# A change to a kernel

A Trainium2 kernel in raw Bass. Each change is traced through the code before it is run; then its result is given, and at the end why.

## The inputs

From the reference program:

~~~python
kernel_name = 'mk_xattn_ffn_d1_seqx_r4_293de5'
~~~

The reference program's inputs, by name, type and shape:

~~~text
x: float32 [2, 512, 512]
ctx_2048: float32 [2, 1024, 512]
L0_xattn_Wq: float32 [512, 512]
L0_xattn_bq: float32 [512]
L0_xattn_Wkv: float32 [512, 1024]
L0_xattn_bkv: float32 [1024]
L0_xattn_Wp: float32 [512, 512]
L0_xattn_bp: float32 [512]
L0_ffn_Wg: float32 [8, 512, 512]
L0_ffn_Wu: float32 [8, 512, 512]
L0_ffn_Wd: float32 [8, 512, 512]
L0_ffn_Wr: float32 [512, 8]
L0_ffn_temperature: float32 [1]
~~~

## The kernel

This version passes the check below. Parts that the changes do not touch are left out, as marked.

~~~python
import concourse.bass as bass
from concourse import mybir
from contextlib import ExitStack
import numpy as np
F32, F16, BF16 = mybir.dt.float32, mybir.dt.float16, mybir.dt.bfloat16
I16, I32 = mybir.dt.int16, mybir.dt.int32
ALU = mybir.AluOpType
ACT = mybir.ActivationFunctionType
AX = mybir.AxisListType
# ... lines 10 to 16 stand in the diff
QT, KT = T // P, S // P
SG = S // 512
WS = 64.0
PS = 2.0 ** 14
Q_BANKS = (4, 5, 7, 3)
# ... lines 22 to 28 left out
class Steps:
    def __init__(self, engine, sem, base=0, passed=None):
        self.engine, self.sem, self.base, self.n, self.passed = engine, sem, base, 0, passed
    def mark(self, instruction):
        self.n += 1
        instruction.then_inc(self.sem, 1)
    def link(self, instruction):
        self.mark(instruction)
        self.engine.wait_ge(self.sem, self.base + self.n)
        if self.passed:
            self.passed()
def before(k, n):
    return max(k - n, 0) if isinstance(k, int) else k - n
def xattn_moe(nc, A_x, A_ctx, A_wq, A_bq, A_wkv, A_bkv, A_wp, A_bp, A_wg, A_wu, A_wd, A_wr, A_temp, out):
# ... lines 43 to 49 left out
    with ctx:
        def sb(name, shape, dt=F32):
            return ctx.enter_context(nc.sbuf_tensor(name, shape, dt))
        def sem(name):
            return ctx.enter_context(nc.semaphore(name))
# ... lines 55 to 57 left out
        spare = sb("spare", [P, 12288])
        work = sb("work", [P, 13824])
        resid = sb("resid", [P, QT, D])
        values_region = sb("values_region", [P, KT * D // 2])
        def view(region, at, words, dt, pattern=None, **dims):
            v = region[:, at:at + words]
            if dt != F32:
                v = v.bitcast(dt)
            return v.rearrange(pattern, **dims) if pattern else v
# ... lines 67 to 69 left out
        tok_T = view(token_region, 0, DK * T, F16, "p (k t) -> p k t", k=2 * DK)
        wkv_raw = view(token_region, 0, DK * 2 * D, F32, "p (c n) -> p c n", c=DK)
        wkv_hl = view(query_region, 0, DK * 2 * D, F16, "p (l c n) -> p l c n", l=2, c=DK)
        v_T = view(spare, 0, DK * S, F32, "p (m k) -> p m k", m=DK)
        wq_hl = view(spare, 8192, 2048, F16, "p (l c n) -> p l c n", l=2, c=DK)
        wp_raw = view(spare, 10240, 2048, F32, "p (c n) -> p c n", c=DK)
        ctx_T = view(work, 0, 8192, F16, "p (g s k t) -> p g s k t", g=SG, s=DK, k=2 * DK)
        ctx_raw = view(work, 8192, 2048, F32, "p (s d) -> p s d", s=DK)
        wq_raw = view(work, 8192, 2048, F32, "p (c n) -> p c n", c=DK)
        ctx_hl = view(work, 10240, 2048, F16, "p (s l d) -> p s l d", s=DK, l=2)
        bias_raw = view(work, 12288, 1024, F32, "p (n d) -> p n d", n=2)
        bias_hi = view(work, 13312, 512, F16, "p (n d) -> p n d", n=2)
        k_cut = [view(values_region, 512 * n, 512, F16, "p (h r d) -> p h r d", h=H, r=2) for n in range(2)]
# ... lines 83 to 85 left out
        x_hl = view(values_region, 3072, 512, F16, "p (l d) -> p l d", l=2)
        bp_all = view(values_region, 3584, 512, F32)
        q_cut = [view(work, 12288 + 512 * n, 512, F16, "p (h r d) -> p h r d", h=H, r=2) for n in range(2)]
        q_i16 = [view(work, 13312 + 256 * n, 256, I16, "p (h d) -> p h d", h=H) for n in range(2)]
# ... lines 90 to 96 stand in the diff
        att_T = view(work, 9216, 512, F16, "p (k t) -> p k t", k=2 * DK)
        q_now = view(work, 9728, 512, F16, "p (h q) -> p h q", h=H // 2)
        wp_hl = view(work, 10240, 2048, F16, "p (l c n) -> p l c n", l=2, c=DK)
        x1 = view(work, 12288, 512, F32)
        x1_norm = view(work, 12800, 512, F32)
        x1_hl = view(work, 13312, 512, F16, "p (l d) -> p l d", l=2)
        g_gt, g_eq = (view(work, 10240 + 512 * n, 512, F32, "p (t a b) -> p t a b", t=QT, a=E) for n in range(2))
        tok_w = view(work, 11264, QT * E * 5 // 2, BF16, "p (t e c) -> p t e c", t=QT, e=E)
        slot = view(work, 11424, QT * E, F32, "p (t e) -> p t e", t=QT)
        mask = view(work, 11488, QT * E // 2, BF16, "p (t e) -> p t e", t=QT)
        w_raw = [view(spare, 2048 * m, 2048, F32, "p (c n) -> p c n", c=DK) for m in range(3)]
        w_hl = [[view(region, at + 2048 * m, 2048, F16, "p (l c n) -> p l c n", l=2, c=DK) for m in range(3)]
                for region, at in ((spare, 6144), (keys_region, 0))]
        y_out = view(keys_region, 6144, 2048, F32, "p (s d) -> p s d", s=DK)
        hid_T = [view(query_region, 2048 * c, 2048, F16, "p (l f t) -> p l f t", l=2, f=DK) for c in range(2)]
        x_sel_T = [view(work, 2048 * c, 2048, F16, "p (s k t) -> p s k t", s=DK, k=2 * DK) for c in range(2)]
        x_sel = [view(work, 4096 + 2048 * c, 2048, F16, "p (s n) -> p s n", s=DK) for c in range(2)]
# ... lines 114 to 123 left out
        wr_hl = sb("wr_hl", [P, 2, DK, E], F16)
        temp = sb("temp", [P, 1])
        r_temp = sb("r_temp", [P, 1])
# ... lines 127 to 138 left out
        ln255 = sb("ln255", [P, 1])
        s_part = sb("s_part", [P, 2, 3])
        s_max = sb("s_max", [P, 2])
        exp_bias = sb("exp_bias", [P, 2])
# ... lines 143 to 149 stand in the diff
            sb(n, [P, QT, E]) for n in ("g_inh", "g_dist", "g_w", "g_zone", "g_fb", "g_tmp", "g_rank"))
        lower_tri = sb("lower_tri", [P, E, E])
        g_sum, g_none, g_has = (sb(n, [P, QT]) for n in ("g_sum", "g_none", "g_has"))
        g_count = sb("g_count", [P, E])
# ... lines 154 to 156 left out
        slot_row = sb("slot_row", [P, HALF], F16)
# ... lines 158 to 162 left out
        psum = ctx.enter_context(nc.psum_tensor("psum", [P, 8, 512], F32))
        def bank(b):
            return psum[:, b, :]
# ... lines 166 to 168 left out
        dve_step, act_step, pool_step = sem("dve_step"), sem("act_step"), sem("pool_step")
        dve_passed, pe_passed = sem("dve_passed"), sem("pe_passed")
# ... lines 171 to 181 left out
        wq_hi, wq_ready, wp_hi, wp_ready = (
            sem(n) for n in ("wq_hi", "wq_ready", "wp_hi", "wp_ready"))
        q_full = sem("q_full")
        q_out, q_cut_ready, qT_in = ([sem(f"{n}{b}") for b in range(2)] for n in ("q_out", "q_cut_ready", "qT_in"))
        scores_full, max_ready, exp_done = sem("scores_full"), sem("max_ready"), sem("exp_done")
        probs_ready, pv_done = sem("probs_ready"), sem("pv_done")
        probsT_in = [sem(f"probsT_in{b}") for b in range(4)]
# ... lines 189 to 196 stand in the diff
        mask_ready, count_full, n_ready = sem("mask_ready"), sem("count_full"), sem("n_ready")
        w_in = [sem(f"w_in{m}") for m in range(3)]
        w_hi = [sem(f"w_hi{m}") for m in range(3)]
        w_ready = [sem(f"w_ready{m}") for m in range(3)]
# ... lines 201 to 209 left out
        stored, sp_passed = sem("stored"), sem("sp_passed")
        block = ctx.enter_context(nc.Block())
        @block.sync
        def _(sp):
            def passed():
                sp.sem_inc(sp_passed, 1)
            def load_ctx(g):
                sp.dma_start(ctx_raw, ctx_g[bass.ds(g, 1)].rearrange("a p s d -> (a p) s d")).then_inc(ctx_in, 16)
# ... lines 218 to 236 left out
            def transpose_x(j):
                sp.wait_ge(x_cut, j + 1)
                passed()
                sp.dma_start_transpose(tok_T[:, :, bass.ds(j * P, P)], x_hl.rearrange("p l d -> p (l d)")).then_inc(xT_in, 16)
# ... lines 241 to 245 left out
            with nc.allow_non_contiguous_dma("small constants"):
                sp.dma_start(bp_all, A_bp.partition_broadcast(P)).then_inc(small_in, 16)
                sp.dma_start(temp[:, :], A_temp.partition_broadcast(P)).then_inc(small_in, 16)
                sp.dma_start(wr_raw[:, :, :], A_wr.rearrange("(c p) e -> p c e", p=P)).then_inc(small_in, 16)
            for n in range(2):
                half = slice(n * QT // 2, (n + 1) * QT // 2)
                sp.dma_start(resid[:, half, :], x_t[:, half, :]).then_inc(x_in[n], 16)
# ... lines 253 to 286 left out
            def transpose_attention(j):
                sp.wait_ge(att_cut, j + 1)
                passed()
                sp.dma_start_transpose(att_T, att_hl.rearrange("p l d -> p (l d)")).then_inc(attT_in, 16)
            def store_rows(j):
# ... lines 292 to 294 left out
                sp.dma_start_transpose(tok_T[:, :, bass.ds(j * P, P)], rows).then_inc(x1T_in, 16)
                sp.dma_start(x1_rows[bass.ds(j * P, P), :], rows).then_inc(rows_stored, 16)
                sp.dma_start(out_rows[bass.ds(j * P, P), :], x1).then_inc(stored, 16)
            def transpose_tile(i, first, after_rows):
                for h in range(H):
                    u = H * i + h
                    sp.wait_ge(probs_ready, u + 1)
                    passed()
# ... lines 303 to 309 stand in the diff
                    if h == 2 and after_rows:
                        store_rows(i - 2)
                    if h == 3 and not first:
                        transpose_attention(i - 1)
# ... lines 314 to 344 left out
            sp.wait_ge(stored, 16 * QT)
        @block.gpsimd
        def _(pool):
            def passed():
                pool.sem_inc(pool_passed, 1)
# ... lines 350 to 355 left out
            pool.sem_inc(const_ready, 2)
# ... lines 357 to 359 left out
            nc.gpsimd.iota(token[:, 0, :], pattern=[[P, QT]], base=0, channel_multiplier=1).then_inc(tri_ready, 1)
            nc.gpsimd.iota(token[:, 1, :], pattern=[[P, QT]], base=0, channel_multiplier=0).then_inc(tri_ready, 1)
            nc.gpsimd.iota(token[:, 2, :], pattern=[[0, QT]], base=0, channel_multiplier=1).then_inc(tri_ready, 1)
            own.link(nc.gpsimd.memset(scratch[:, :], 1.0))
            own.link(nc.gpsimd.tensor_copy(ones[:, :], scratch[:, :]))
            own.link(nc.gpsimd.affine_select(out=scratch[:, :], in_=scratch[:, :], compare_op=ALU.is_gt, fill=0.0,
                                             base=0, pattern=[[1, P]], channel_multiplier=-1))
            nc.gpsimd.tensor_copy(earlier[:, :], scratch[:, :]).then_inc(tri_ready, 1)
            own.link(nc.gpsimd.memset(lower_tri[:, :, :], 1.0))
            nc.gpsimd.affine_select(out=lower_tri[:, :, :], in_=lower_tri[:, :, :], compare_op=ALU.is_gt, fill=0.0,
                                    base=0, pattern=[[1, E], [-1, E]], channel_multiplier=0).then_inc(tri_ready, 1)
# ... lines 371 to 385 left out
            def x_low(j):
                pool.wait_ge(x_hi, j + 1)
                nc.gpsimd.tensor_tensor(x_hl[:, 1, :], x_norm, x_hl[:, 0, :], ALU.subtract).then_inc(x_cut, 1)
                nc.gpsimd.tensor_tensor(row(j), row(j), bp_all, ALU.add).then_inc(x_biased, 1)
# ... lines 390 to 394 left out
            pool.sem_inc(ln_ready, 1)
# ... lines 396 to 400 left out
            def queries_now(i, second):
                pairs = slice(DK * second, DK * second + DK)
                nc.gpsimd.tensor_copy(q_now[:, pairs, :], q_int[:, pairs, bass.ds(i * P, P)]).then_inc(q_now_ready, 1)
            norm_steps = 15
            def attention_lo(j):
                pool.wait_ge(att_hi, j + 1)
                nc.gpsimd.tensor_tensor(att_hl[:, 1, :], att, att_hl[:, 0, :], ALU.subtract).then_inc(att_cut, 1)
            def normalise(j):
                pool.wait_ge(x1_stats, j + 1)
# ... lines 410 to 413 left out
                nc.gpsimd.tensor_scalar(x1_norm, x1, ln1_mv[:, 0:1], ln1_y[:, :], ALU.subtract, ALU.mult).then_inc(x1_normed, 1)
                assert own.n == norm_steps
                pool.wait_ge(x1_hi, j + 1)
                nc.gpsimd.tensor_tensor(x1_hl[:, 1, :], x1_norm, x1_hl[:, 0, :], ALU.subtract).then_inc(x1_cut, 1)
            def next_queries(i, second):
                pool.wait_ge(scores_full, 3 * H * (i - 1) + 3 * (H // 2) * (1 + second))
# ... lines 420 to 425 left out
            own.base, own.n = own.base + own.n, 0
            pool.wait_ge(wp_hi, DK)
            for c in range(DK):
                own.link(nc.gpsimd.tensor_scalar(wp_raw[:, c, :], wp_raw[:, c, :], v_fold[:, c:c + 1], None, ALU.mult))
                nc.gpsimd.tensor_tensor(wp_hl[:, 1, c, :], wp_raw[:, c, :], wp_hl[:, 0, c, :], ALU.subtract).then_inc(wp_ready, 1)
# ... lines 431 to 433 left out
            norm_base = own.base + own.n
            with pool.Fori(0, QT - 2) as j:
                next_queries(j + 1, 1)
                attention_lo(j)
                next_queries(j + 2, 0)
                normalise(j)
# ... lines 440 to 446 stand in the diff
                pool.wait_ge(selT_in[par], 64 * i)
                passed()
                for t in range(DK):
                    nc.gpsimd.indirect_dma_start(
                        x_sel[par][:, t, :], None, x1_rows, bass.IndirectOffsetOnAxis(ap=slot_tok[par][:, t:t + 1], axis=0)
                    ).then_inc(gathered[par][t], 16)
            def scatter(i, par):
                k = 2 * i + par
                for t in range(DK):
# ... lines 456 to 458 left out
                    nc.gpsimd.indirect_dma_start(
                        out_rows, bass.IndirectOffsetOnAxis(ap=slot_tok[par][:, t:t + 1], axis=0), y_out[:, t, :], None,
                        compute_op=ALU.add).then_inc(y_added[t], 16)
# ... lines 462 to 476 left out
            pool.wait_ge(stored, 16 * QT)
# ... lines 478 to 482 left out
        def _(act):
# ... lines 484 to 487 left out
            def wkv_high(n):
                act.wait_ge(wkv_in[n], 16)
                part = slice(n * D, (n + 1) * D)
                nc.scalar.activation(wkv_hl[:, 0, :, part], wkv_raw[:, :, part], ACT.Copy, scale=WS).then_inc(wkv_hi, 1)
# ... lines 492 to 494 left out
            nc.scalar.activation(bias_hl[0:1, :, :], bias_raw[0:1, :, :], ACT.Copy, scale=WS).then_inc(bias_cut, 1)
            wkv_high(0)
            nc.scalar.activation(bias_hi[32:33, :, :], bias_raw[32:33, :, :], ACT.Copy, scale=WS).then_inc(bias_cut, 1)
            wkv_high(1)
            act.wait_ge(small_in, 64)
            def key_group(g, following):
                for t in range(DK):
# ... lines 502 to 506 left out
                    nc.scalar.activation(v_T[:, t, bass.ds(g * 512, 512)], bank(2 + b), ACT.Identity,
                                         bias=bv_col[:, t:t + 1], scale=1.0 / WS).then_inc(v_out[b], 1)
# ... lines 509 to 518 left out
            nc.scalar.activation(wq_hl[:, 0], wq_raw, ACT.Copy, scale=WS).then_inc(wq_hi, 1)
# ... lines 520 to 522 left out
            with act.Fori(0, QT // 2) as i:
                nc.scalar.activation(v_i16[:, bass.ds(i, 1), :].rearrange("p a k -> p (a k)"),
                                     v_T[:, bass.ds(i, 1), :].rearrange("p a k -> p (a k)"), ACT.Copy,
                                     scale=v_rstep[:, bass.ds(i, 1)]).then_inc(v_rounded, 1)
                nc.scalar.activation(wp_hl[:, 0, bass.ds(i, 1), :].rearrange("p a n -> p (a n)"),
                                     wp_raw[:, bass.ds(i, 1), :].rearrange("p a n -> p (a n)"), ACT.Copy,
                                     scale=v_fold[:, bass.ds(i, 1)]).then_inc(wp_hi, 1)
                for b in range(2):
                    act.wait_ge(q_out[b], i + 1)
                    act.wait_ge(qT_in[b], 16 * i)
                    nc.scalar.activation(q_cut[b], q_i16[b].unsqueeze(2).to_broadcast([P, H, 2, HD]), ACT.Copy
                                         ).then_inc(q_cut_ready[b], 1)
            def cut_weights(k, par, m):
# ... lines 536 to 542 stand in the diff
                act.wait_ge(x1T_in, 16 * j)
                act.wait_ge(rows_stored, 16 * j)
                nc.scalar.activation(x1_hl[:, 0, :], x1_norm, ACT.Copy).then_inc(x1_hi, 1)
            def attention_tile(i, first, after_rows):
                for h in range(H):
                    u = H * i + h
                    act.wait_ge(max_ready, u + 1)
                    nc.scalar.activation(exp_bias[:, h % 2:h % 2 + 1], s_max[:, h % 2:h % 2 + 1], ACT.Identity,
                                         bias=ln255[:, :], scale=q_step_now[:, 1, h:h + 1]).then_inc(act_step, 1)
                    act.wait_ge(act_step, u + 1)
                    if not first or h >= 2:
                        act.wait_ge(probs_ready, u - 1)
                    for part, (b, n, at) in enumerate(((6, 1, 1536), (3 * (h % 2), 3, 0))):
                        nc.scalar.activation(
                            p_int[h % 2][:, at:at + n * 512].rearrange("p (b k) -> p b k", b=n),
                            psum[:, b:b + n, :], ACT.Exp, bias=exp_bias[:, h % 2:h % 2 + 1],
                            scale=q_step_now[:, 0, h:h + 1], accum_out=p_part[:, h, part:part + 1]).then_inc(exp_done, 1)
                    if h == 1 and after_rows:
                        cut_rows(i - 2)
                    if h == 3 and not first:
                        cut_attention(i - 1)
            attention_tile(0, True, False)
# ... lines 565 to 578 stand in the diff
                k = 2 * i + par
                def hidden_hi(f):
                    act.wait_ge(hidden_ready[f % 2], 2 * k + f // 2 + 1)
                    nc.scalar.activation(hid_T[par][:, 0, f, :], hidden[f % 2], ACT.Copy).then_inc(hid_hi, 1)
                for f in range(DK):
                    act.wait_ge(gate_full, DK * k + f + 1)
                    act.wait_ge(hidden_ready[f % 2], 2 * k + f // 2)
                    nc.scalar.activation(tanh_g[f % 2], bank(f % 2), ACT.Tanh, scale=0.5 / WS).then_inc(tanh_ready, 1)
                    if f:
                        hidden_hi(f - 1)
                    if following and f in (1, 2):
                        cut_weights(k + 1, 1 - par, f - 1)
                hidden_hi(DK - 1)
                if following:
                    cut_weights(k + 1, 1 - par, 2)
# ... lines 594 to 614 left out
        def _(dve):
            own = Steps(dve, dve_step)
            def heads(v):
                return v.rearrange("p (h d) -> p h d", h=H)
            def each(v):
                return v.unsqueeze(2).to_broadcast([P, H, HD])
            def ctx_low(g):
                dve.wait_ge(ctx_hi, g + 1)
                nc.vector.tensor_tensor(ctx_hl[:, :, 1, :], ctx_raw, ctx_hl[:, :, 0, :], ALU.subtract).then_inc(ctx_cut, 1)
            def wkv_low(n):
                part = slice(n * D, (n + 1) * D)
                dve.wait_ge(wkv_hi, n + 1)
                nc.vector.scalar_tensor_tensor(wkv_hl[:, 1, :, part], wkv_raw[:, :, part], WS, wkv_hl[:, 0, :, part],
                                               ALU.mult, ALU.subtract).then_inc(wkv_ready, 1)
# ... lines 629 to 631 left out
            nc.vector.scalar_tensor_tensor(bias_hl[32:33, :, :], bias_raw[32:33, :, :], WS, bias_hi[32:33, :, :],
                                           ALU.mult, ALU.subtract).then_inc(bias_ready, 1)
            wkv_low(1)
            key_steps = 3
            def keys(g, t, own):
# ... lines 637 to 641 left out
                nc.vector.tensor_tensor(k_int[b], heads(bank(b)), each(k_rstep[:, :]), ALU.mult).then_inc(k_out[b], 1)
# ... lines 643 to 646 left out
            def normalise_x(j):
# ... lines 648 to 650 left out
                dve.sem_inc(dve_passed, 1)
                nc.vector.tensor_scalar(x_norm, row, ln_mean[:, bass.ds(j, 1)], ln_rstd[:, bass.ds(j, 1)],
                                        ALU.subtract, ALU.mult).then_inc(x_norm_ready, 1)
            def x_statistics(n, own):
# ... lines 655 to 657 left out
                if n == 1:
                    dve.wait_ge(dve_step, own.base + own.n)
                    for t in range(QT):
                        ins = nc.vector.bn_aggr(ln_mv[:, t, :], ln_stats[:, t, :])
                    ins.then_inc(ln_summed, 1)
            def key_group(g, base, following, first=False):
# ... lines 664 to 676 left out
                dve.sem_inc(v_max_done, 1)
                nc.vector.tensor_reduce(v_part[:, :, bass.ds(g, 1)].rearrange("p m a -> p (m a)"),
                                        v_T[:, :, bass.ds(g * 512, 512)], AX.X, ALU.max, apply_absolute_value=True
# ... lines 680 to 685 left out
            nc.vector.scalar_tensor_tensor(wq_hl[:, 1], wq_raw, WS, wq_hl[:, 0], ALU.mult, ALU.subtract).then_inc(wq_ready, 1)
            key_group(SG - 1, head + key_steps * DK * (SG - 1), False)
            own = Steps(dve, dve_step, head + key_steps * DK * SG)
            dve.wait_ge(v_max_done, 2 * SG)
            own.link(nc.vector.tensor_reduce(v_amax[:, :], v_part[:, :, :], AX.X, ALU.max))
            own.link(nc.vector.tensor_scalar(v_step[:, :], v_amax[:, :], 1.0 / 127.0, 1e-8, ALU.mult, ALU.max))
            nc.vector.reciprocal(v_rstep[:, :], v_step[:, :]).then_inc(v_scaled, 1)
            nc.vector.tensor_scalar(v_fold[:, :], v_step[:, :], PS, None, ALU.mult).then_inc(v_scaled, 1)
# ... lines 694 to 700 stand in the diff
            dve.wait_ge(tri_ready, 5)
            def query_pair(i, i2):
                own = Steps(dve, dve_step, head + 2 * query_steps * i)
                for b in range(2):
                    q_bank = bank(Q_BANKS[2 * i2 + b])
                    quantum = q_quantum[:, bass.ds(2 * i + b, 1), :].rearrange("p a h -> p (a h)")
                    dve.wait_ge(q_full, 2 * i + b + 1)
                    own.link(nc.vector.tensor_reduce(q_amax[:, :], heads(q_bank), AX.X, ALU.max, apply_absolute_value=True))
                    own.link(nc.vector.tensor_scalar(quantum, q_amax[:, :], q_scale / WS / 127.0, 1e-8, ALU.mult, ALU.max))
                    dve.sem_inc(dve_passed, 1)
                    own.link(nc.vector.reciprocal(q_rstep[:, :], quantum))
                    dve.wait_ge(q_cut_ready[b], i)
                    nc.vector.scalar_tensor_tensor(q_i16[b], heads(q_bank), q_scale / WS, each(q_rstep[:, :]),
# ... lines 714 to 717 left out
                dve.sem_inc(dve_passed, 1)
                nc.vector.tensor_copy(v_T_int[:, bass.ds(i, 1), :].rearrange("p a k -> p (a k)"),
                                      v_i16[:, bass.ds(i, 1), :].rearrange("p a k -> p (a k)")).then_inc(v_halved, 1)
            with dve.Fori(0, QT // 4) as i:
                query_pair(2 * i, 0)
                query_pair(2 * i + 1, 1)
            own = Steps(dve, dve_step, head + query_steps * QT)
            for n, sign in enumerate((1.0, -1.0)):
                own.mark(nc.vector.tensor_scalar(q_step[:, :, n, :], q_quantum[:, :, :], sign / WS, None, ALU.mult))
# ... lines 727 to 764 stand in the diff
                                               ALU.mult, ALU.subtract).then_inc(w_ready[m], 1)
            def attention_tile(i, base, first):
# ... lines 767 to 805 stand in the diff
            own.link(nc.vector.tensor_scalar(y.bitcast(I32), var.bitcast(I32), -0.5, float(RSQRT_GUESS), ALU.mult, ALU.add))
            for _ in range(3):
                own.link(nc.vector.tensor_tensor(t, y, y, ALU.mult))
                own.link(nc.vector.tensor_tensor(t, t, var, ALU.mult))
                own.link(nc.vector.tensor_scalar(t, t, -0.5, 1.5, ALU.mult, ALU.add))
                own.link(nc.vector.tensor_tensor(y, y, t, ALU.mult))
            nc.vector.tensor_scalar(x1_norm, x1, mean, y, ALU.subtract, ALU.mult).then_inc(x1_normed, 1)
            dve.wait_ge(x1_hi, QT)
            nc.vector.tensor_tensor(x1_hl[:, 1, :], x1_norm, x1_hl[:, 0, :], ALU.subtract).then_inc(x1_cut, 1)
# ... lines 815 to 829 stand in the diff
            dve.wait_ge(dist_exp, 2)
            own.link(nc.vector.tensor_tensor(g_w[:, :, :], g_w[:, :, :], g_zone[:, :, :], ALU.mult))
            own.link(nc.vector.tensor_reduce(g_sum[:, :], g_w[:, :, :], AX.X, ALU.add))
            own.mark(nc.vector.tensor_scalar(g_none[:, :], g_sum[:, :], 1e-8, None, ALU.is_lt))
            own.mark(nc.vector.tensor_scalar(g_has[:, :], g_sum[:, :], 1e-8, None, ALU.is_ge))
            mine = g_fb[:, :, :].unsqueeze(3).to_broadcast([P, QT, E, E])
            others = g_fb[:, :, :].unsqueeze(2).to_broadcast([P, QT, E, E])
            own.mark(nc.vector.tensor_tensor(g_gt, others, mine, ALU.is_gt))
            own.mark(nc.vector.tensor_tensor(g_eq, others, mine, ALU.is_equal))
            dve.wait_ge(dve_step, own.base + own.n)
# ... lines 840 to 842 left out
            own.link(nc.vector.tensor_tensor(g_gt, g_gt, g_eq, ALU.add))
            own.link(nc.vector.tensor_reduce(g_rank[:, :, :], g_gt, AX.X, ALU.add))
            own.link(nc.vector.scalar_tensor_tensor(g_fb[:, :, :], g_rank[:, :, :], 2.0, g_fb[:, :, :], ALU.is_lt, ALU.mult))
            own.link(nc.vector.tensor_reduce(g_sum[:, :], g_fb[:, :, :], AX.X, ALU.add))
# ... lines 847 to 851 left out
            dve.wait_ge(dve_step, own.base + own.n)
# ... lines 853 to 869 left out
            nc.vector.tensor_reduce(n_max[:, :], bank(1)[:, QT * E:QT * E + E], AX.X, ALU.max).then_inc(n_ready, 1)
# ... lines 871 to 876 left out
            def select_tokens(own, e, first_slot):
                own.link(nc.vector.tensor_scalar(slot_now[:, :], slot[:, :, bass.ds(e, 1)].rearrange("p t a -> p (t a)"),
                                                 float(-first_slot), None, ALU.add))
                for t in range(QT):
                    ins = nc.vector.tensor_scalar(select[:, t, :], slot_row[:, :], slot_now[:, t:t + 1], None, ALU.is_equal)
                ins.then_inc(select_ready, 1)
            def slots(own, i, par):
# ... lines 884 to 886 left out
                parts = bank(7)[:, 0:5 * DK].rearrange("p (s c) -> p s c", c=5)
                own.link(nc.vector.tensor_reduce(slot_tok_f[:, :], parts[:, :, 0:2], AX.X, ALU.add))
                own.mark(nc.vector.tensor_copy(slot_tok[par][:, :], slot_tok_f[:, :]))
                nc.vector.tensor_reduce(slot_w[par][:, :], parts[:, :, 2:5], AX.X, ALU.add).then_inc(slots_ready, 1)
            def expert(i, par, base, e, first_slot, following):
                own = Steps(dve, dve_step, base)
                k = 2 * i + par
                after = (i, 1) if par == 0 else (i + 1, 0)
# ... lines 895 to 917 left out
            def experts(k0, first_slot, base):
# ... lines 919 to 925 left out
                base = base + own.n
# ... lines 927 to 934 left out
            base = experts(0, 0, own.base + own.n)
# ... lines 936 to 938 left out
        def _(pe):
            def product(out, lhs, rhs, pieces=range(DK), start=True, stop=True):
                terms = [(c, a, b) for c in pieces for a, b in PASSES]
                for n, (c, a, b) in enumerate(terms):
                    ins = nc.tensor.matmul(out, lhs(a, c), rhs(b, c), start=start and n == 0, stop=stop and n == len(terms) - 1)
                return ins
            def add_bias(out, n):
                return nc.tensor.matmul(out, bias_one[0:33, :], bias_hl[0:33, n, :], start=False, stop=True)
            with pe.Fori(0, SG) as g:
# ... lines 948 to 950 left out
                for t in range(DK):
# ... lines 952 to 957 left out
                    add_bias(bank(b), 0).then_inc(k_full, 1)
                    pe.wait_ge(wkv_ready, 2)
                    pe.wait_ge(v_out[b], 2 * g + t // 2)
                    product(bank(2 + b), lambda a, c: wkv_hl[:, a, c, D + t * P:D + t * P + P], ctx_cols).then_inc(v_full, 1)
            pe.wait_ge(wq_ready, 1)
            with pe.Fori(0, QT // 4) as i:
                for n in range(4):
# ... lines 965 to 970 left out
                    pe.sem_inc(pe_passed, 1)
                    product(bank(Q_BANKS[n]), lambda a, c: tok_T[:, a * DK + c, bass.ds(t * P, P)], lambda b, c: wq_hl[:, b, c, :], stop=False)
                    add_bias(bank(Q_BANKS[n]), 1).then_inc(q_full, 1)
                for b in range(2):
                    pe.wait_ge(q_out[b], 2 * i + 1)
# ... lines 976 to 1004 stand in the diff
                rows = slice(64 * (h % 2), 64 * (h % 2) + 64)
                if h % (H // 2) == 0:
                    pe.wait_ge(q_now_ready, 2 * i + h // (H // 2) + 1)
                if first and h == 1:
                    for b in range(2):
                        pe.wait_ge(q_out[b], QT // 2)
                if not first or h >= 2:
                    pe.wait_ge(exp_done, 2 * u - 2)
                for piece in range(4):
                    if piece == 3 and (not first or h >= 1):
                        pe.wait_ge(exp_done, 2 * u - 1)
                    ins = nc.tensor.matmul(bank(6 if piece == 3 else 3 * (h % 2) + piece), q_now[rows, h // 2, :],
                                           key_parts[rows, h // 2, piece * 512:piece * 512 + 512], start=True, stop=True)
                    if piece >= 1:
                        ins.then_inc(scores_full, 1)
# ... lines 1020 to 1044 stand in the diff
                    ins = nc.tensor.matmul(bank(1)[:, t * E:t * E + E], (earlier if r == t else ones)[:, :], mask[:, r, :],
                                           start=r == 0, stop=r == min(t, QT - 1))
            ins.then_inc(count_full, 1)
            def list_slots(i, par, e):
# ... lines 1049 to 1051 left out
                for s in range(DK):
                    for t in range(QT):
                        ins = nc.tensor.matmul(bank(7)[:, 5 * s:5 * s + 5], select[:, t, s * P:s * P + P],
                                               tok_w[:, t, bass.ds(e, 1), :].rearrange("p a c -> p (a c)"),
                                               start=t == 0, stop=t == QT - 1)
                ins.then_inc(list_full, 1)
            def expert(i, par, e, following):
# ... lines 1059 to 1075 left out
                for t in range(DK):
                    pe.wait_ge(y_ready[t % 2], 2 * k + t // 2)
                    for last in (False, True):
                        if t == 0:
                            pe.wait_ge(hid_cut, DK * k + DK - 1 + last)
                        ins = product(bank(4 + t % 2), lambda a, d: hid_T[par][:, a, d, t * P:t * P + P],
                                      lambda b, d: down[:, b, d, :], pieces=[DK - 1] if last else range(DK - 1),
                                      start=not last, stop=last)
                    ins.then_inc(down_full, 1)
# ... lines 1085 to 1113 left out
~~~

## The check

Each version is built for the chip and then run in the instruction-level simulator with its race detector on. The run must end, and the outputs must be finite and agree with the reference within bounds. A version can fail by a data race, a semaphore race, a deadlock, NaN or inf, wrong values, a read of memory that it has not written, or a refusal by the build. The simulator fills memory that was never written with NaN and refuses most reads of bytes that still belong to an earlier tile. The race detector takes semaphore waits and drains, with what follows from them, as order. Queue order serves between TensorE's matmuls and transposes, except in the row-tile case below; on another engine it does not order a compute instruction's write after an earlier compute instruction's read, whatever the distance. It also counts as data races, when nothing orders them, two engines on one PSUM bank and 32-partition quadrant, reads included; two matmuls from different row tiles of one tiling mode into one bank and quadrant; and two Pool instructions in which different Q7 cores both read or both write the same 16 partitions, the cores being counted from each operand's start partition. A wait on an engine's compute instruction covers its earlier compute instructions. Most reads of SBUF or PSUM bytes last written under another tensor's name are refused, padding included.

## Change 1, to the kernel above

~~~diff
--- before.py
+++ after.py
@@ -10,7 +10,7 @@
 P = 128
 T, S, D = 1024, 2048, 512
 H, HD = 16, 32
-HQ = 4
+HQ = 8
 E, F = 8, 512
 HALF = T // 2
 DK = D // P
@@ -90,7 +90,7 @@
         v_i16 = view(work, 0, DK * S // 2, I16, "p (m k) -> p m k", m=DK)
         v_T_int = view(work, 4096, DK * S // 2, F16, "p (m k) -> p m k", m=DK)
         p_int = [view(work, 1024 * n, 1024, I16) for n in range(2)]
-        p_half = [view(work, 2048 + 1024 * n, 1024, F16) for n in range(2)]
+        p_half = [view(region, at, 1024, F16) for region, at in ((work, 2048), (work, 3072), (spare, 10240), (spare, 11264))]
         p_T = [view(work, 4096 + 1024 * n, 1024, F16, "p (t q) -> p t q", t=KT) for n in range(4)]
         att = view(work, 8192, 512, F32)
         att_hl = view(work, 8704, 512, F16, "p (l d) -> p l d", l=2)
@@ -143,7 +143,7 @@
         p_part = sb("p_part", [P, H, 2])
         p_sum = sb("p_sum", [P, HQ])
         p_rsum = sb("p_rsum", [P, HQ])
-        ln1_stats = sb("ln1_stats", [P, 6])
+        ln1_stats = sb("ln1_stats", [P, 2, 6])
         ln1_mv = sb("ln1_mv", [P, 2])
         ln1_var, ln1_y, ln1_t = (sb(n, [P, 1]) for n in ("ln1_var", "ln1_y", "ln1_t"))
         g_inh, g_dist, g_w, g_zone, g_fb, g_tmp, g_rank = (
@@ -189,8 +189,7 @@
         att_ready, att_cut, attT_in = (sem(n) for n in ("att_ready", "att_cut", "attT_in"))
         proj_full, proj_out, x1T_in = (sem(n) for n in ("proj_full", "proj_out", "x1T_in"))
         att_hi, x1_normed, x1_hi, x1_cut = sem("att_hi"), sem("x1_normed"), sem("x1_hi"), sem("x1_cut")
-        q_now_ready, x1_stats, pool_passed, x1_summed = (
-            sem(n) for n in ("q_now_ready", "x1_stats", "pool_passed", "x1_summed"))
+        q_now_ready, x1_stats, pool_passed = (sem(n) for n in ("q_now_ready", "x1_stats", "pool_passed"))
         logits_full = sem("logits_full")
         neg_exp, dist_ready, dist_exp = sem("neg_exp"), sem("dist_ready"), sem("dist_exp")
         tri_ready = sem("tri_ready")
@@ -303,7 +302,7 @@
                     if not first or h >= 4:
                         sp.wait_ge(pv_done, u - 3)
                         passed()
-                    sp.dma_start_transpose(p_T[h % 4], p_half[h % 2]).then_inc(probsT_in[h % 4], 16)
+                    sp.dma_start_transpose(p_T[h % 4], p_half[h % 4]).then_inc(probsT_in[h % 4], 16)
                     if first and h in (9, 11, 13):
                         sp.wait_ge(v_rounded, DK)
                         load_weights(0, 0, [(h - 9) // 2])
@@ -440,7 +439,6 @@
             next_queries(QT - 1, 1)
             attention_lo(QT - 2)
             normalise(QT - 2)
-            attention_lo(QT - 1)
             def gather(i, par):
                 k = 2 * i + par
                 pool.wait_ge(slots_ready, k + 1)
@@ -536,7 +534,7 @@
                 act.wait_ge(w_in[m], 16 * k + 16)
                 nc.scalar.activation(w_hl[par][m][:, 0], w_raw[m], ACT.Copy, scale=WS).then_inc(w_hi[m], 1)
             def cut_attention(j):
-                act.wait_ge(att_ready, HQ * j + HQ)
+                act.wait_ge(att_ready, 2 * j + 2)
                 nc.scalar.activation(att_hl[:, 0, :], att, ACT.Copy).then_inc(att_hi, 1)
             def cut_rows(j):
                 act.wait_ge(x1_normed, j + 1)
@@ -565,14 +563,18 @@
             attention_tile(1, False, False)
             with act.Fori(2, QT) as i:
                 attention_tile(i, False, True)
+            cut_weights(0, 0, 0)
+            cut_rows(QT - 2)
+            cut_weights(0, 0, 1)
             cut_attention(QT - 1)
-            cut_rows(QT - 2)
-            for m in range(3):
-                cut_weights(0, 0, m)
+            for b in range(4):
+                act.wait_ge(probsT_in[b], 16 * H // 4 * QT)
+            cut_weights(0, 0, 2)
             cut_rows(QT - 1)
+            act.wait_ge(logits_full, 1)
+            nc.scalar.activation(g_inh[:, :, :], bank(2)[:, 0:QT * E].rearrange("p (t e) -> p t e", t=QT), ACT.Exp,
+                                 scale=r_temp[:, 0:1]).then_inc(neg_exp, 1)
             act.wait_ge(dist_ready, 1)
-            nc.scalar.activation(g_inh[:, :, :], g_tmp[:, :, :], ACT.Exp, scale=-1.0).then_inc(neg_exp, 1)
-            act.wait_ge(dist_ready, 2)
             nc.scalar.activation(g_w[:, :, :], g_dist[:, :, :], ACT.Exp, scale=-1.0 / 0.1).then_inc(dist_exp, 1)
             nc.scalar.activation(g_fb[:, :, :], g_dist[:, :, :], ACT.Exp, scale=-1.0 / 0.3).then_inc(dist_exp, 1)
             def expert(i, par, following):
@@ -694,7 +696,8 @@
             dve.wait_ge(small_in, 64)
             own.link(nc.vector.tensor_scalar(wr_hl[:, 0], wr_raw[:, :, :], WS, None, ALU.mult))
             own.mark(nc.vector.scalar_tensor_tensor(wr_hl[:, 1], wr_raw[:, :, :], WS, wr_hl[:, 0], ALU.mult, ALU.subtract))
-            own.mark(nc.vector.reciprocal(r_temp[:, :], temp[:, :]))
+            own.link(nc.vector.reciprocal(r_temp[:, :], temp[:, :]))
+            own.mark(nc.vector.tensor_scalar(r_temp[:, :], r_temp[:, :], -1.0 / WS, None, ALU.mult))
             q_scale = float(1.0 / np.sqrt(np.float32(HD)))
             query_steps = 3
             head = own.base + own.n
@@ -727,38 +730,32 @@
             dve.wait_ge(dve_step, own.base + own.n)
             base = own.base + own.n
             def convert(i, h):
-                dve.wait_ge(exp_done, 2 * (H * i + h) + 2)
-                if h >= 2:
-                    dve.wait_ge(probsT_in[(h - 2) % 4], 64 * i + 16 * ((h - 2) // 4 + 1))
-                else:
-                    dve.wait_ge(probsT_in[(h - 2) % 4], 64 * i)
-                nc.vector.tensor_copy(p_half[h % 2], p_int[h % 2]).then_inc(probs_ready, 1)
+                dve.wait_ge(exp_done, 2 * H * i + 2 * h + 2)
+                nc.vector.tensor_copy(p_half[h % 4], p_int[h % 2]).then_inc(probs_ready, 1)
+            def add_sums(n, own):
+                these = slice(HQ * n, HQ * n + HQ)
+                own.mark(nc.vector.tensor_tensor(p_sum[:, :], p_part[:, these, 0], p_part[:, these, 1], ALU.add))
+            def invert_sums(own):
+                dve.wait_ge(dve_step, own.base + own.n - 1)
+                own.mark(nc.vector.reciprocal(p_rsum[:, :], p_sum[:, :]))
             def divide(i, n, own):
-                these = slice(HQ * n, HQ * n + HQ)
-                own.link(nc.vector.tensor_tensor(p_sum[:, :], p_part[:, these, 0], p_part[:, these, 1], ALU.add))
-                own.link(nc.vector.reciprocal(p_rsum[:, :], p_sum[:, :]))
+                dve.wait_ge(dve_step, own.base + own.n)
                 dve.wait_ge(pv_done, H * i + HQ * n + HQ)
                 if n == 0:
                     dve.wait_ge(att_cut, i)
-                at = (n % 2) * HQ * HD
-                nc.vector.tensor_tensor(heads(att)[:, these, :], bank(7)[:, at:at + HQ * HD].rearrange("p (h d) -> p h d", h=HQ),
+                these = slice(HQ * n, HQ * n + HQ)
+                nc.vector.tensor_tensor(heads(att)[:, these, :], bank(7)[:, 0:HQ * HD].rearrange("p (h d) -> p h d", h=HQ),
                                         p_rsum[:, :].unsqueeze(2).to_broadcast([P, HQ, HD]), ALU.mult).then_inc(att_ready, 1)
-            def after_attention(j, h, own):
-                if h == 3:
-                    divide(j, 3, own)
-                if h in (11, 15):
-                    half = slice(256 * (h == 15), 256 * (h == 15) + 256)
-                    if h == 11:
-                        dve.wait_ge(stored, 16 * j)
-                    dve.wait_ge(proj_full, 2 * j + (h == 15) + 1)
-                    link = nc.vector.scalar_tensor_tensor(x1[:, half], bank(7)[:, 256:512], 1.0 / PS,
-                                                          resid[:, bass.ds(j, 1), half].rearrange("p a d -> p (a d)"), ALU.mult, ALU.add)
-                    link.then_inc(proj_out, 1)
-                if h == 15:
-                    dve.wait_ge(proj_out, 2 * j + 2)
-                    own.link(nc.vector.bn_stats(ln1_stats[:, :], x1))
-                    dve.sem_inc(x1_summed, 1)
-                    nc.vector.bn_aggr(ln1_mv[:, :], ln1_stats[:, :]).then_inc(x1_stats, 1)
+            def add_projection(j, half, source):
+                columns = slice(256 * half, 256 * half + 256)
+                dve.wait_ge(proj_full, 2 * j + half + 1)
+                nc.vector.scalar_tensor_tensor(x1[:, columns], source, 1.0 / PS, resid[:, bass.ds(j, 1), columns].rearrange("p a d -> p (a d)"),
+                                               ALU.mult, ALU.add).then_inc(proj_out, 1)
+            def half_statistics(j, half, own):
+                dve.wait_ge(proj_out, 2 * j + half + 1)
+                own.mark(nc.vector.bn_stats(ln1_stats[:, half, :], x1[:, 256 * half:256 * half + 256]))
+            def mean_and_variance():
+                nc.vector.bn_aggr(ln1_mv[:, :], ln1_stats[:, :, :].rearrange("p n s -> p (n s)")).then_inc(x1_stats, 1)
             def cut_weights(k, par, m):
                 dve.wait_ge(w_hi[m], k + 1)
                 nc.vector.scalar_tensor_tensor(w_hl[par][m][:, 1], w_raw[m], WS, w_hl[par][m][:, 0],
@@ -767,39 +764,69 @@
                 own = Steps(dve, dve_step, base)
                 for h in range(H):
                     u = H * i + h
+                    if h == 4 and first:
+                        dve.wait_ge(wp_ready, DK)
                     if h >= 2:
                         convert(i, h - 2)
                     elif not first:
                         convert(i - 1, H + h - 2)
-                    if not first:
-                        after_attention(i - 1, h, own)
-                    if h in (7, 11, 15):
-                        divide(i, h // 4 - 1, own)
-                    if h in (0, H // 2):
-                        half = slice(h, h + H // 2)
+                    if h == 4 and not first:
+                        divide(i - 1, 1, own)
+                    if h == 12:
+                        divide(i, 0, own)
+                    if h in (10, 14) and not first:
+                        if h == 10:
+                            dve.wait_ge(stored, 16 * (i - 1))
+                        add_projection(i - 1, h // 14, bank(7)[:, 256:512])
+                    if h in (11, 15) and not first:
+                        half_statistics(i - 1, h // 15, own)
+                        statistics = own.n
+                    first_bank = 3 * (h % 2)
+                    dve.wait_ge(scores_full, 3 * H * i + 3 * h + 1)
+                    nc.vector.tensor_reduce(s_part[:, h % 2, 0:1], psum[:, first_bank:first_bank + 2, :], AX.XY, ALU.max)
+                    dve.wait_ge(scores_full, 3 * H * i + 3 * h + 2)
+                    nc.vector.tensor_reduce(s_part[:, h % 2, 1:2], bank(first_bank + 2), AX.X, ALU.max)
+                    dve.wait_ge(scores_full, 3 * H * i + 3 * h + 3)
+                    own.mark(nc.vector.tensor_reduce(s_part[:, h % 2, 2:3], bank(6), AX.X, ALU.max))
+                    parts = own.n
+                    if h in (0, 4):
+                        half = slice(2 * h, 2 * h + H // 2)
                         own.mark(nc.vector.tensor_copy(
                             q_step_now[:, :, half], q_step[:, bass.ds(i, 1), :, half].rearrange("p a n h -> p (a n) h")))
-                    first_bank = 3 * (h % 2)
-                    dve.wait_ge(scores_full, 3 * u + 1)
-                    nc.vector.tensor_reduce(s_part[:, h % 2, 0:1], psum[:, first_bank:first_bank + 2, :], AX.XY, ALU.max)
-                    dve.wait_ge(scores_full, 3 * u + 2)
-                    nc.vector.tensor_reduce(s_part[:, h % 2, 1:2], bank(first_bank + 2), AX.X, ALU.max)
-                    dve.wait_ge(scores_full, 3 * u + 3)
-                    own.link(nc.vector.tensor_reduce(s_part[:, h % 2, 2:3], bank(6), AX.X, ALU.max))
+                    if h == 10 or h == 2 and not first:
+                        add_sums(h // 10 ^ 1, own)
+                    if h == 11 or h == 3 and not first:
+                        invert_sums(own)
+                    dve.wait_ge(dve_step, own.base + parts)
                     nc.vector.tensor_reduce(s_max[:, h % 2:h % 2 + 1], s_part[:, h % 2, :], AX.X, ALU.max).then_inc(max_ready, 1)
+                    if h == 15 and not first:
+                        dve.wait_ge(dve_step, own.base + statistics)
+                        dve.sem_inc(dve_passed, 1)
+                        mean_and_variance()
                 return own.n
             base += attention_tile(0, base, True)
-            per_tile = H + 2 + 2 * HQ + 1
+            per_tile = H + 2 + 4 + 2
             with dve.Fori(1, QT) as i:
                 assert attention_tile(i, base + per_tile * (i - 1), False) == per_tile
             base += per_tile * (QT - 1)
             own = Steps(dve, dve_step, base)
-            for h in (H - 2, H - 1):
-                convert(QT - 1, h)
-            for h in range(H):
-                after_attention(QT - 1, h, own)
-                if h in (4, 5):
-                    cut_weights(0, 0, h - 4)
+            convert(QT - 1, H - 2)
+            dve.wait_ge(probsT_in[(H - 5) % 4], 64 * (QT - 1) + 16 * ((H - 5) // 4 + 1))
+            convert(QT - 1, H - 1)
+            add_sums(1, own)
+            dve.wait_ge(dve_step, own.base + own.n)
+            own.mark(nc.vector.reciprocal(p_rsum[:, :], p_sum[:, :]))
+            cut_weights(0, 0, 0)
+            divide(QT - 1, 1, own)
+            dve.wait_ge(att_hi, QT)
+            nc.vector.tensor_tensor(att_hl[:, 1, :], att, att_hl[:, 0, :], ALU.subtract).then_inc(att_cut, 1)
+            cut_weights(0, 0, 1)
+            dve.wait_ge(stored, 16 * (QT - 1))
+            for half in range(2):
+                add_projection(QT - 1, half, bank(half)[:, 0:256])
+                half_statistics(QT - 1, half, own)
+            dve.wait_ge(dve_step, own.base + own.n)
+            mean_and_variance()
             dve.wait_ge(x1_stats, QT)
             mean, var, y, t = ln1_mv[:, 0:1], ln_a[:, 0:1], ln_rstd[:, 0:1], ln_b[:, 0:1]
             own.link(nc.vector.tensor_scalar(var, ln1_mv[:, 1:2], LN_EPS, None, ALU.add))
@@ -815,15 +842,11 @@
             cut_weights(0, 0, 2)
             def tokens(v):
                 return v.unsqueeze(2).to_broadcast([P, QT, E])
-            dve.wait_ge(logits_full, 1)
-            zs = nc.vector.tensor_scalar(g_tmp[:, :, :], bank(0)[:, 0:QT * E].rearrange("p (t e) -> p t e", t=QT), 1.0 / WS, r_temp[:, 0:1], ALU.mult, ALU.mult)
-            zs.then_inc(dist_ready, 1)
             dve.wait_ge(neg_exp, 1)
             own.link(nc.vector.tensor_scalar(g_inh[:, :, :], g_inh[:, :, :], 1.0, None, ALU.add))
             own.link(nc.vector.reciprocal(g_inh[:, :, :], g_inh[:, :, :]))
             own.link(nc.vector.tensor_scalar(g_tmp[:, :, :], g_inh[:, :, :], GOLDEN_CENTER, None, ALU.subtract))
-            own.link(nc.vector.tensor_scalar(g_dist[:, :, :], g_tmp[:, :, :], -1.0, None, ALU.mult))
-            nc.vector.tensor_tensor(g_dist[:, :, :], g_dist[:, :, :], g_tmp[:, :, :], ALU.max).then_inc(dist_ready, 1)
+            nc.vector.scalar_tensor_tensor(g_dist[:, :, :], g_tmp[:, :, :], -1.0, g_tmp[:, :, :], ALU.mult, ALU.max).then_inc(dist_ready, 1)
             own.link(nc.vector.tensor_scalar(g_zone[:, :, :], g_inh[:, :, :], GOLDEN_UPPER, None, ALU.is_le))
             own.link(nc.vector.scalar_tensor_tensor(g_zone[:, :, :], g_inh[:, :, :], GOLDEN_LOWER, g_zone[:, :, :],
                                                     ALU.is_ge, ALU.mult))
@@ -976,29 +999,32 @@
             for b in range(2):
                 pe.wait_ge(kT_in[b], 16 * KT // 2)
             def values(i, h, after=False):
-                n, at = h // HQ, (h // HQ) % 2 * HQ * HD + h % HQ * HD
+                n = h // HQ
                 if h % HQ == 0:
-                    pe.wait_ge(att_ready, HQ * i + n)
-                if h in (8, 12) and after:
-                    pe.wait_ge(proj_out, 2 * (i - 1) + h // 4 - 1)
+                    pe.wait_ge(att_ready, 2 * i + n)
+                if h in (6, 10) and after:
+                    pe.wait_ge(proj_out, 2 * (i - 1) + (1 if h == 6 else 2))
                 if not after and h == 0:
                     pe.wait_ge(vT_in, 16 * DK)
                 pe.wait_ge(probsT_in[h % 4], 64 * i + 16 * (h // 4 + 1))
+                at = h % HQ * HD
                 for t in range(KT):
                     ins = nc.tensor.matmul(bank(7)[:, at:at + HD], p_T[h % 4][:, t, :],
                                            v_int[:, t, h * HD:h * HD + HD], start=t == 0, stop=t == KT - 1)
                 ins.then_inc(pv_done, 1)
+            def project(out, j, first, columns):
+                if first:
+                    pe.wait_ge(wp_ready, DK)
+                    pe.wait_ge(attT_in, 16 * j + 16)
+                return product(out, lambda a, c: att_T[:, a * DK + c, :], lambda b, c: wp_hl[:, b, c, columns])
             def after_attention(j, h):
-                if 7 <= h <= 14:
-                    n = h - 7
-                    if n == 0:
-                        pe.wait_ge(wp_ready, DK)
-                        pe.wait_ge(attT_in, 16 * j + 16)
-                    if n % 4 == 0:
-                        pe.wait_ge(proj_out, 2 * j + n // 4)
-                    ins = product(bank(7)[:, 256 + n % 4 * 64:320 + n % 4 * 64], lambda a, c: att_T[:, a * DK + c, :],
-                                  lambda b, c: wp_hl[:, b, c, n * 64:n * 64 + 64])
-                    if n % 4 == 3:
+                if h in (8, 9, 12, 13):
+                    half, piece = (h - 8) // 4, h % 4
+                    if piece == 0:
+                        pe.wait_ge(proj_out, 2 * j + half)
+                    ins = project(bank(7)[:, 256 + piece * P:256 + piece * P + P], j, h == 8,
+                                  slice(256 * half + piece * P, 256 * half + piece * P + P))
+                    if piece:
                         ins.then_inc(proj_full, 1)
             def scores(i, h, first):
                 u = H * i + h
@@ -1020,25 +1046,28 @@
             def attention_tile(i, first):
                 for h in range(H):
                     scores(i, h, first)
-                    if h >= 3:
-                        values(i, h - 3, not first)
+                    if h >= 4:
+                        values(i, h - 4, not first)
                     elif not first:
-                        values(i - 1, h - 3 + H)
+                        values(i - 1, h - 4 + H, True)
                     if not first:
                         after_attention(i - 1, h)
             attention_tile(0, True)
             with pe.Fori(1, QT) as i:
                 attention_tile(i, False)
-            for h in range(H - 3, H):
-                values(QT - 1, h)
-            for h in range(H):
-                after_attention(QT - 1, h)
+            def logits(t):
+                return product(bank(2)[:, t * E:t * E + E], lambda a, c: tok_T[:, a * DK + c, t * P:t * P + P],
+                               lambda b, c: wr_hl[:, b, c, :])
+            for h in range(H - 4, H):
+                values(QT - 1, h, True)
+            pe.wait_ge(exp_done, 2 * H * QT)
+            pe.wait_ge(x1T_in, 16 * (QT - 1))
+            for t in range(QT - 1):
+                logits(t)
+            for half in range(2):
+                project(bank(half)[:, 0:256], QT - 1, half == 0, slice(256 * half, 256 * half + 256)).then_inc(proj_full, 1)
             pe.wait_ge(x1T_in, 16 * QT)
-            pe.wait_ge(proj_out, 2 * QT)
-            for t in range(QT):
-                ins = product(bank(0)[:, t * E:t * E + E], lambda a, c: tok_T[:, a * DK + c, t * P:t * P + P],
-                              lambda b, c: wr_hl[:, b, c, :])
-            ins.then_inc(logits_full, 1)
+            logits(QT - 1).then_inc(logits_full, 1)
             pe.wait_ge(mask_ready, 1)
             for t in range(QT + 1):
                 for r in range(min(t + 1, QT)):
~~~

### Trace

1. Inventory in diff order.
- `HQ` 4→8: `p_sum`, `p_rsum`, bank 7 columns.
- `p_half`: four buffers, two new ones at spare 10240 and 11264.
- `ln1_stats` becomes [P,2,6]; `x1_summed` is removed.
- SP transposes `p_half[h % 4]`.
- Pool loses `attention_lo(QT - 1)`.
- ACT: `att_ready` counts 2 per tile; tail reordered; it waits on all `probsT_in`; its exp reads bank 2 with `r_temp`.
- DVE: `r_temp` gets -1/WS; `convert` loses its DMA wait; sums, divides, projection and statistics are split and moved; the tail and gating are rewritten.
- PE: values lag 4 instead of 3; projection in 128-column pieces; tail uses banks 0, 1, 2.

2. `p_half` reuse. Does anything hold `convert` of head u until the transpose of u-4 has read the buffer? DVE runs convert(u) at step u+2, after waiting at step u+1 for all three `scores_full` increments of u+1. PE issues scores(u+1) after values(u-4), which waited for `probsT_in` of u-4 at its full 16. Trips: convert(0,4) at h=6 follows scores(5), after values(0) at PE h=4. convert(i-1,15) at h=1 follows scores(i,0), after values(i-1,11). convert(i,0) at h=2 follows scores(i,1), after values(i-1,12). Tail: convert(7,14) follows scores(15), after values(10). convert(7,15) has the explicit wait `probsT_in[3]` ≥ 448+48 = 496, exactly head 11; head 15's DMA cannot start before this convert. Ordered everywhere.

3. Aliases of spare 10240..12287: `wp_raw`, and `w_hl[0][2]` (6144+4096). The first write there is convert(0,2) at h=4, behind `dve.wait_ge(wp_ready, DK)`. Pool's four increments follow its writes and reads of `wp_raw`, and Pool itself waited `wp_hi` ≥ 4, which covers ACT's reads. At the end ACT waits each `probsT_in[b]` for 16*16//4*8 = 512 = 64*8 before `cut_weights(0, 0, 2)`, and DVE writes the low half only after `w_hi[2]`. `w_hl[0][0]` and `[1]` end at 10240, so their early cuts miss `p_half`.

4. Could the `wp_ready` wait form a cycle? ACT gives `wp_hi` before its attention loop. Pool's wp loop has no printed wait on scores. Lines 420-425 are left out; if a `next_queries(1, 0)` stood there it would wait on scores of head 7 and close a cycle. The printed lines show none, so this stays a residual risk.

5. Bank 7, with eight heads in columns 0..255. divide(i-1,1) at DVE h=4 waits `pv_done` 16i, reached at PE h=3; the next PE write, values(i,0) at h=4, waits `att_ready` 2i. divide(i,0) at h=12 waits values(i,7) from PE h=11; values(i,8) at h=12 waits 2i+1. Projection half 0 ends at PE h=9, and values(i,6) waits `proj_out` 2(i-1)+1. Half 1 ends at h=13, and values(i,10) waits 2(i-1)+2. No DVE read overlaps a PE write. `start=True` clears the bank's bits, as the Trainium skill's PSUM page states, but each group of 16 or 12 matmuls ends before another opens, so finished data stays.

6. Liveness of a middle tile. ACT at h=3 waits `att_ready` 2i, given at DVE h=4, which needs exp of head 2 and values(i-1,15) from PE h=3: both earlier. SP takes attention after head 3's transpose, whose convert is at DVE h=5. PE needs `attT_in` only at h=8, and DVE needs `proj_full` at h=10. No cycle.

7. DVE counts. Marks per tile: 16 parts, 2 copies, 2 sums, 2 inverts, 2 statistics = 24 = `H + 2 + 4 + 2`. `h // 10 ^ 1` gives 0 at h=10 and 1 at h=2. `invert_sums` waits n-1, which drops only the current parts mark and includes the sum. Both divides wait on the full n, including the reciprocal. Overwrites of `p_sum`, `p_rsum` and `s_part` have intervening `dve_step` waits on later instructions.

8. `p_part` and `q_step_now`. Sums of heads 8..15 at h=2 follow the `exp_done` wait at h=1; heads 0..7 at h=10 follow the wait for exp of head 8. ACT rewrites them only after a later `max_ready`. The copy at h=4 writes columns 8..15, last read by exp(i-1,15), already waited for. The h=0 copy now follows the parts reduction but precedes the instruction that raises `max_ready`, which covers it.

9. Statistics. Each half waits its own `proj_out`; the aggregate waits `statistics`, which contains both. Is rewriting `ln1_stats` and `ln1_mv` ordered after earlier reads? `stored` ≥ 16(i-1) at h=10 implies Pool's normalise(i-2), which waited `x1_stats`. Closed. Halves of 256 have equal counts, and 12 values reach `bn_aggr`.

10. Tail, attention. DVE raises `att_cut` where Pool did. Could the 8th increment mix with Pool's? DVE waited `att_cut` ≥ 7 in divide(7,0), so Pool's seven precede it. `att_hi` 8 orders `att_hl[0]`. The previous transpose's read of `att_hl` is covered through `attT_in`, `proj_full` and `att_ready`.

11. Tail order. ACT does weights 0, rows 6, weights 1, attention 7. Rows 6 need `x1_stats` 7, raised at tile 7 h=15. DVE produces attention 7 before waiting `stored` ≥ 112. SP's tail is left out, but row storage 6 and attention 7 are each obtainable without the other, so either order proceeds. PE waits `x1T_in` ≥ 112 before projecting, and nothing behind that wait is needed for rows 6.

12. Tail PSUM. `exp_done` ≥ 256 frees banks 0, 1 and 2; DVE's maxima precede those exps. DVE reads bank 0 after `proj_full` 15 while PE writes bank 1, then bank 1 after 16. ACT reads bank 2 after `logits_full`. The count matmuls in bank 1 follow `mask_ready`, raised after DVE's projection reads. Is `r_temp` ready? The reciprocal is linked before the in-place scale, and ACT has since waited many `max_ready` values. The Trainium skill's ScalarE page gives func(scale*in), so exp(-logit/(WS*temp)) equals the former value.

13. Gating. `g_dist` = max(-tmp, tmp) in one legal two-input operation after a linked write; `dist_ready` is raised once and ACT waits for 1. The removed increment and second wait go together. DVE's `neg_exp` wait orders `g_inh`.

14. Weighing. No fault was reached. The riskiest access is DVE's write into `p_half[2]` and `p_half[3]` over `wp_raw`, closed by `dve.wait_ge(wp_ready, DK)`, with reuse closed by the values lag and the explicit 496 wait. Left-out Pool and SP lines carry the remaining doubt. The forecast is a pass.

Verdict before the run: it passes the check (chance of passing: 84 in 100).

### Result

The version passed the check.

## Why change 1 passed

A near version failed with a data race:

~~~text
RaceCondition: Single-core race (core 0)
READ(p_rsum) without proper synchronization with prior op WRITE(p_rsum) which is DVE instruction #223, but this READ is only synchronized with DVE instructions through #222.
Prior Instruction I-3185 : DVE Reciprocal wait:S[dve_step]>=102 out=[dt.float32@p_rsum_set:[[8, 128], [1, 8]]] in=[dt.float32@p_sum_set:[[8, 128], [1, 8]]]  update:S[dve_step]++1
Current Instruction I-3192 : DVE TensorTensor wait:S[att_cut]>=0 out=[dt.float32@work_set+8192:[[13824, 128], [1, 256]]] in=[dt.float32@psum_set+3584:[[4096, 128], [1, 256]], dt.float32@p_rsum_set:[[8, 128], [1, 8], [0, 32]]] op=AluOpType.mult  update:S[att_ready]++1
~~~

From that version to this one:

~~~diff
--- before.py
+++ after.py
@@ -739,5 +739,6 @@
                 dve.wait_ge(dve_step, own.base + own.n - 1)
                 own.mark(nc.vector.reciprocal(p_rsum[:, :], p_sum[:, :]))
-            def divide(i, n):
+            def divide(i, n, own):
+                dve.wait_ge(dve_step, own.base + own.n)
                 dve.wait_ge(pv_done, H * i + HQ * n + HQ)
                 if n == 0:
@@ -771,7 +772,7 @@
                         convert(i - 1, H + h - 2)
                     if h == 4 and not first:
-                        divide(i - 1, 1)
+                        divide(i - 1, 1, own)
                     if h == 12:
-                        divide(i, 0)
+                        divide(i, 0, own)
                     if h in (10, 14) and not first:
                         if h == 10:
@@ -810,12 +811,12 @@
             base += per_tile * (QT - 1)
             own = Steps(dve, dve_step, base)
-            for h in (H - 2, H - 1):
-                convert(QT - 1, h)
+            convert(QT - 1, H - 2)
+            dve.wait_ge(probsT_in[(H - 5) % 4], 64 * (QT - 1) + 16 * ((H - 5) // 4 + 1))
+            convert(QT - 1, H - 1)
             add_sums(1, own)
             dve.wait_ge(dve_step, own.base + own.n)
             own.mark(nc.vector.reciprocal(p_rsum[:, :], p_sum[:, :]))
             cut_weights(0, 0, 0)
-            dve.wait_ge(dve_step, own.base + own.n)
-            divide(QT - 1, 1)
+            divide(QT - 1, 1, own)
             dve.wait_ge(att_hi, QT)
             nc.vector.tensor_tensor(att_hl[:, 1, :], att, att_hl[:, 0, :], ALU.subtract).then_inc(att_cut, 1)
~~~

The easiest break is on the vector queue. At h == 11 `invert_sums` writes `p_rsum`. The reduction into `s_max` that follows waits only for `own.base + parts`, a mark taken before the reciprocal. At h == 12 `divide(i, 0, own)` reads `p_rsum`. `dve.wait_ge(dve_step, own.base + own.n)` at the top of `divide` includes the reciprocal's mark.

The near version's `divide(i, n)` lacked that wait. Its message names the pair: the Reciprocal, waiting `dve_step` >= 102, and a TensorTensor with `att_cut` >= 0, which is n == 0 in tile 0, so the h == 12 call. By count, the sum is mark 102, the parts reduction 103 and the reciprocal 104. The last `dve_step` wait before the read asked for 103, which agrees with "only synchronized with DVE instructions through #222" while the reciprocal is #223.

The deciding rule, from the check and the message, is that queue order on this engine does not order a read after a write. The VectorE skill page also denies that the DRAIN makes this safe, but it says one intervening DVE op removes the measured stale read. Here the `s_max` reduction and `convert(0, 10)` lie between. The near version on a chip: not run.

The trace in hindsight. The forecast was right. Step 7 decided it: it recounted 24 marks per tile, saw that n-1 "drops only the current parts mark", and found that the divides wait on the full n, including the reciprocal. It closed the near version's exact hazard, though step 14 ranked the `p_half` overlay as riskier.

The recounts of 24 marks, `exp_done` 256, `probsT_in` 512, `stored` 112 and `proj_full` 15 agree with the code.

Step 4 rested on left-out Pool lines, step 11 on the left-out SP tail, and step 5's "12 matmuls" on `PASSES`, which is not printed. The pass settles the cycle doubts of steps 4 and 11 for this check.

To carry over. When a linked pair of vector instructions is split so that other work runs between producer and consumer, check that a wait or an explicit drain between the two covers the producer: a wait does if it counts the producer's own mark or a later compute instruction's on that engine, not just a mark taken before it.
